# A change to a kernel

A Trainium2 kernel in Tile. Each change is traced through the code before it is run; then its result is given, and at the end why.

## The inputs

The reference program's inputs, by name, type and shape:

~~~text
L0_attn_x: float32 [16, 256, 128]
L0_attn_W_qkv: float32 [128, 384]
L0_attn_ln_gamma: float32 [8]
L0_attn_ln_beta: float32 [8]
L0_attn_W_proj: float32 [128, 128]
L0_attn_b_proj: float32 [128]
L0_ffn_Wqkv: float32 [6, 128, 3072]
L0_ffn_q_scale: float32 [6, 64]
L0_ffn_k_scale: float32 [6, 64]
L0_ffn_Wo: float32 [6, 1024, 128]
L0_ffn_ln_g: float32 [6, 128]
L0_ffn_ln_b: float32 [6, 128]
L0_ffn_W1: float32 [6, 128, 682]
L0_ffn_b1: float32 [6, 682]
L0_ffn_W2: float32 [6, 341, 128]
L0_ffn_b2: float32 [6, 128]
~~~

## The kernel

This version passes the check below.

~~~python
from contextlib import ExitStack
import numpy as np
import concourse.bass as bass
import concourse.tile as tile
from concourse import mybir
from concourse.masks import make_identity
from concourse._compat import with_exitstack
F32 = mybir.dt.float32
FR = mybir.dt.float32r
HP = mybir.dt.float16
BF = mybir.dt.bfloat16
AF = mybir.ActivationFunctionType
ALU = mybir.AluOpType
AX = mybir.AxisListType
PSUM = bass.MemoryType.PSUM
DEPTH = 6
LAYERS = 6
WB = 2
NV = 3
NSUM = 6
LAG_S, LAG_P, LAG_V, LAG_W = 1, 2, 3, 5
AT_P = tuple(c / 6 for c in range(6))
AT_E, AT_V, AT_W, AT_S = (0.2, 0.3), (0.1, 0.45), (0.47,), (0.72,)
AT_F = ((0.86,), (0.06, 0.74, 0.88), (0.03, 0.27, 0.8), (0.1, 0.35))
AT_L = 0.71
SECOND_GATE = 4
LOAD_AT = 6
LOAD_T = 10
SPLIT = (2, 3, 2, 1)
SPLIT0 = (2, 2, 2, 1, 1)
USE = dict(p=0, t=1, w=1, s=2, f=3)
USE_V = (1, 2)
LQ0, LH0, LS0, LO0, LN0 = 2, 4, 6, 7, 9
F0 = (0.3, 0.3, 0.6, 0.4, 0.6, 0.3)
NB = 16
NG = 4
GB = 4
H = 16
EPS = 1e-5
CHUNKS = ((0, 128), (128, 128), (256, 85))
SDIV = 16.0
QPRE = 2.0 / SDIV
KPRE = 4.0
MASK = 1e30
VPRE = 16.0
WOPRE = 64.0
WPRE = 64.0
W1PRE = 32.0
@with_exitstack
def kernel_body(
    ctx: ExitStack,
    tc: tile.TileContext,
    x_in,
    w0,
    g0,
    be0,
    wp0,
    bp0,
    wqkv,
    qsc,
    ksc,
    wo,
    lng,
    lnb,
    w1,
    b1,
    w2,
    b2,
    tabs,
    masks,
    out,
):
    nc = tc.nc
    V, S, G, T = nc.vector, nc.scalar, nc.gpsimd, nc.tensor
    dma = nc.sync.dma_start
    const = ctx.enter_context(tc.tile_pool(name="const", bufs=1))
    dpool = ctx.enter_context(tc.tile_pool(name="dram", bufs=1, space=bass.MemoryType.DRAM))
    ident = const.tile([128, 128], F32, name="ident")
    make_identity(nc, ident)
    onesm = const.tile([128, 128], F32, name="onesm")
    G.memset(onesm, 1.0 / 128.0)
    center = const.tile([128, 128], F32, name="center")
    V.tensor_tensor(center, ident, onesm, ALU.subtract)
    epst = const.tile([128, 1], F32, name="epst")
    G.memset(epst, EPS)
    tiny = const.tile([128, 1], F32, name="tiny")
    G.memset(tiny, 1e-36)
    xg = [const.tile([128, GB, 257], F32, name=f"xg{g}") for g in range(NG)]
    for g in range(NG):
        G.memset(xg[g][64:128, :, 0:1], 0.0)
    r1d = [dpool.tile([128, 8, 128], F32, name=f"r1d{g}") for g in range(NG)]
    wpool = ctx.enter_context(tc.tile_pool(name="wpool", bufs=1))
    w2s = [wpool.tile([128, 3, 128], F32, name=f"w2t{n}") for n in range(2)]
    b1s = [wpool.tile([128, 2, 3], F32, name=f"b1t{n}") for n in range(2)]
    for n in range(2):
        G.memset(w2s[n], 0.0)
        G.memset(b1s[n], 0.0)
    w1s = [wpool.tile([128, 2, 2, 384], HP, name=f"w1hl{n}") for n in range(2)]
    wos = [wpool.tile([128, 2, 8, 128], HP, name=f"wohl{n}") for n in range(2)]
    b2s = [wpool.tile([128, 1], F32, name=f"b2t{n}") for n in range(2)]
    wqs = [[wpool.tile([128, 2, 512], HP, name=f"wqkv{k}_{n}") for n in range(6)] for k in range(2)]
    tqs = {}
    class Tl:
        pass
    last_pe = []
    def here(made):
        if last_pe:
            tc.add_manual_dep(
                made.ins,
                last_pe[0].name,
                mybir.DependencyInfo(mybir.DependencyClass.NoSync, mybir.DependencyReason.DATA),
                reason="plan",
            )
    def fetch(*args):
        here(dma(*args))
    def wraw():
        return wpool.tile([128, 512], F32, name="wraw", bufs=2)
    def halves(dst, raw, by):
        here(S.activation(dst[:, 0], raw, AF.Copy, scale=by))
        here(V.scalar_tensor_tensor(dst[:, 1], raw, by, dst[:, 0], ALU.mult, ALU.subtract))
    def column(dst, src):
        fetch(dst, src.rearrange("(f o) -> f o", o=1))
    class Piece:
        def __init__(self, load, *steps):
            self.load, self.steps = load, steps
    def piece_qkv(i, n):
        h = Tl()
        def load():
            h.raw = wraw()
            fetch(h.raw, wqkv[i][:, n * 512 : n * 512 + 512])
        return Piece(load, lambda: halves(wqs[i % 2][n], h.raw, WPRE))
    def piece_wo(i, hb):
        h = Tl()
        m = slice(hb * 4, hb * 4 + 4)
        def load():
            h.raw = wraw().rearrange("p (m c) -> p m c", c=128)
            fetch(h.raw, wo[i][:, m])
        return Piece(load, lambda: halves(wos[i % 2][:, :, m], h.raw, WOPRE))
    def piece_tq(i):
        h = Tl()
        def load():
            h.tab = wraw().rearrange("p (s j f g d) -> p s j f g d", s=2, j=2, f=2, g=2)
            fetch(h.tab, tabs)
            h.rep = wpool.tile([128, 2, 64], F32, name="rep", bufs=1)
            for s, src in ((0, qsc), (1, ksc)):
                fetch(h.rep[:, s], src[i].partition_broadcast(128))
        def step(s):
            if s == 0:
                tqs[i] = wpool.tile([128, 2, 2, 2, 2, 32], F32, name="tq", bufs=2)
            tq = tqs[i]
            rep = h.rep[:, s].rearrange("p (f o d) -> p f o d", f=2, o=1).to_broadcast([128, 2, 2, 32])
            for pt in range(2):
                here(V.tensor_tensor(tq[:, s, pt], h.tab[:, s, pt], rep, ALU.mult))
        return Piece(load, lambda: step(0), lambda: step(1))
    def piece_w1(i, t, bank, mm):
        h = Tl()
        w1hl, b1t = w1s[i % 2], b1s[i % 2]
        def load():
            h.gb = wpool.tile([128, 2], F32, name="gb", bufs=2)
            column(h.gb[:, 0:1], lng[i])
            column(h.gb[:, 1:2], lnb[i])
            h.raw = wraw()
            G.memset(h.raw[:, 341:384], 0.0)
            fetch(h.raw[:, 0:341], w1[i][:, t * 341 : t * 341 + 341])
            for n, (a, k) in enumerate(CHUNKS):
                column(b1t[0:k, t, n : n + 1], b1[i][t * 341 + a : t * 341 + a + k])
        def shift():
            pm = bank()
            for n in range(3):
                mm(pm[:, n : n + 1], h.raw[:, n * 128 : n * 128 + 128], h.gb[:, 1:2], start=(n == 0), stop=(n == 2))
            V.tensor_tensor(b1t[:, t], b1t[:, t], pm[:, 0:3], ALU.add)
            if t == 0:
                V.tensor_scalar(b1t[:, 0], b1t[:, 0], W1PRE, None, ALU.mult)
            here(V.tensor_scalar(h.raw[:, 0:384], h.raw[:, 0:384], h.gb[:, 0:1], None, ALU.mult))
        def centre():
            pm = bank()
            mm(pm[:, 0:384], center, h.raw[:, 0:384], start=True, stop=True)
            S.copy(h.raw[:, 0:384], pm[:, 0:384])
            halves(w1hl[:, :, t], h.raw[:, 0:384], W1PRE)
        return Piece(load, shift, centre)
    def piece_w2(i):
        w2t = w2s[i % 2]
        def load():
            for n, (a, k) in enumerate(CHUNKS):
                fetch(w2t[0:k, n], w2[i][a : a + k])
            column(b2s[i % 2], b2[i])
        return Piece(load, lambda: here(V.tensor_scalar(w2t, w2t, 1.0 / W1PRE, None, ALU.mult)))
    def weights(i, bank, mm):
        pieces = [piece_qkv(i, n) for n in range(6)] + [piece_wo(i, hb) for hb in range(2)] + [piece_tq(i)]
        pieces += [piece_w1(i, t, bank, mm) for t in range(2)] + [piece_w2(i)]
        pieces[0].load()
        yield
        for k, one in enumerate(pieces):
            for n, step in enumerate(one.steps):
                if n == len(one.steps) - 1 and k + 1 < len(pieces):
                    pieces[k + 1].load()
                step()
                yield
    S.preload_act_table_set("natural_log_exp_and_others")
    def merge(parts):
        todo = []
        for off, n, gen in parts:
            for c in range(n):
                todo.append(((c + off) / n, len(todo), gen))
        for _, _, gen in sorted(todo, key=lambda e: e[:2]):
            next(gen, None)
    def merge_at(parts):
        todo = [(at, k, gen) for k, (places, gen) in enumerate(parts) for at in places]
        for _, _, gen in sorted(todo, key=lambda e: e[:2]):
            next(gen, None)
    def pin(made):
        if last_pe:
            tc.add_manual_dep(
                made.ins,
                last_pe[0].name,
                mybir.DependencyInfo(mybir.DependencyClass.NoSync, mybir.DependencyReason.DATA),
                reason="pin",
            )
        last_pe[:] = [made.ins]
    before, opened = [], []
    def behind(made, *firsts):
        for first in firsts:
            tc.add_manual_dep(
                made.ins,
                first.name,
                mybir.DependencyInfo(mybir.DependencyClass.NoSync, mybir.DependencyReason.DATA),
                reason="table",
            )
    def tab(*args, **how):
        made = S.activation(*args, **how)
        if opened:
            behind(made, opened[-1])
        before.append(made.ins)
    def gelu(*args, first=False, **how):
        made = S.activation(*args, **how)
        if first:
            behind(made, *before)
            del before[:]
        else:
            behind(made, opened[-1])
        opened[:] = [made.ins]
        return made
    def mul(*args, **how):
        pin(T.matmul(*args, **how))
    def flip(*args):
        pin(T.transpose(*args))
    def first_attention(p1, p2, p3, pqp, psp0, pop, pyp, ptp=None):
        ptp = ptp or pyp
        def rsqrt(dst, src, scale):
            if dst.shape[1] != 128:
                S.activation(dst, src, AF.Ln, bias=epst, scale=scale)
                S.activation(dst, dst, AF.Exp, scale=-0.5)
                return
            n = dst.shape[1]
            a = p3.tile([128, n], F32, name=f"rqa{n}")
            b = p3.tile([128, n], F32, name=f"rqb{n}")
            V.tensor_scalar(b, src, scale, EPS, ALU.mult, ALU.add)
            S.activation(a, b, AF.Ln)
            S.activation(a, a, AF.Exp, scale=-0.5)
            V.tensor_tensor(b, b, a, ALU.mult)
            V.tensor_tensor(b, b, a, ALU.mult)
            V.tensor_scalar(b, b, -0.5, 1.5, ALU.mult, ALU.add)
            V.tensor_tensor(dst, b, a, ALU.mult)
        def row_stats(xt, pre):
            mu = p3.tile([128, 4], F32, name=f"{pre}mu")
            rs = p3.tile([128, 4], F32, name=f"{pre}rs")
            sq = p3.tile([128, 128], F32, name="sq0")
            for t in range(4):
                S.activation(sq, xt[:, t], AF.Copy, scale=-1.0 / 128.0, accum_out=mu[:, t : t + 1])
            for t in range(4):
                S.activation(sq, xt[:, t], AF.Square, bias=mu[:, t : t + 1], accum_out=rs[:, t : t + 1])
            rsqrt(rs, rs, 1.0 / 128.0)
            return mu, rs
        U = {}
        class Unit:
            pass
        def load_x(u):
            e = U[u] = Unit()
            e.xt = p3.tile([128, 4, 128], F32, name="xt", bufs=5)
            dma(e.xt, x_in[2 * u : 2 * u + 2].rearrange("b (j t) c -> t (b j) c", j=2))
        w0r = p1.tile([128, 384], F32, name="w0r", bufs=1)
        load_x(0)
        dma(w0r, w0)
        wp = p3.tile([128, 2, 128], F32, name="wp", bufs=1)
        for c in range(2):
            dma(wp[c * 64 : c * 64 + 64], wp0)
        gam = p1.tile([128, 8], F32, name="gam", bufs=1)
        bet = p1.tile([128, 8], F32, name="bet", bufs=1)
        bpt = p3.tile([128, 128], F32, name="bpt", bufs=1)
        dma(gam, g0.partition_broadcast(128))
        dma(bet, be0.partition_broadcast(128))
        dma(bpt, bp0.partition_broadcast(128))
        pm = pqp.tile([128, 512], F32, name="pq")
        T.matmul(pm[:, 0:384], onesm, w0r, start=True, stop=True)
        V.tensor_tensor(w0r, w0r, pm[:, 0:384], ALU.subtract)
        w3 = w0r[:, 0:256].rearrange("p (h d) -> p h d", d=8)
        wm = p1.tile([128, 32], F32, name="wm", bufs=1)
        V.tensor_reduce(wm, w3, AX.X, ALU.add)
        V.tensor_scalar(wm, wm, 0.125, None, ALU.mult)
        V.tensor_tensor(w3, w3, wm.unsqueeze(2).to_broadcast([128, 32, 8]), ALU.subtract)
        w0hl = p1.tile([128, 2, 384], FR, name="w0hl", bufs=1)
        V.tensor_copy(w0hl[:, 0], w0r)
        V.tensor_tensor(w0hl[:, 1], w0r, w0hl[:, 0].bitcast(F32), ALU.subtract)
        NV0 = 12
        v0 = [p3.tile([128, 2, 8, 18], HP, name=f"v0_{t}", bufs=1) for t in range(NV0)]
        for t in range(NV0):
            G.memset(v0[t][:, 0, :, 16:18], 1.0)
            G.memset(v0[t][:, 1, :, 16:18], 0.0)
        def stage_load(u):
            if u:
                load_x(u)
            e = U[u]
            _, e.rs = row_stats(e.xt, "a")
            e.rv = p1.tile([128, 4], F32, name="rv")
            V.tensor_scalar(e.rv, e.rs, VPRE, None, ALU.mult)
            yield
            e.xnt = p1.tile([128, 2, 4, 128], FR, name="xnt")
            pt = ptp.tile([128, 4, 128], F32, name="pt" if ptp is not pyp else "py")
            for t in range(4):
                T.transpose(pt[:, t], e.xt[:, t], ident)
            S.copy(e.xnt[:, 0], pt)
            V.tensor_tensor(e.xnt[:, 1], pt, e.xnt[:, 0].bitcast(F32), ALU.subtract)
            G.tensor_tensor(e.xt, e.xt, bpt.unsqueeze(1).to_broadcast([128, 4, 128]), ALU.add)
            yield
        def stage_qkv(u):
            e = U[u]
            e.qk = p1.tile([128, 4, 256], F32, name="qk")
            for t in range(4):
                pq = pqp.tile([128, 512], F32, name="pq")
                for n, (a, b) in enumerate(((0, 0), (0, 1), (1, 0))):
                    T.matmul(pq[:, 0:384], e.xnt[:, a, t], w0hl[:, b], start=(n == 0), stop=(n == 2))
                S.activation(e.qk[:, t], pq[:, 0:256], AF.Copy, scale=e.rs[:, t : t + 1])
                v = v0[(4 * u + t) % NV0]
                pv = pq[:, 256:384].rearrange("p (m e) -> p m e", m=8)
                rv = e.rv[:, t : t + 1]
                S.activation(v[:, 0, :, 0:16], pv, AF.Copy, scale=rv)
                V.scalar_tensor_tensor(v[:, 1, :, 0:16], pv, rv, v[:, 0, :, 0:16], ALU.mult, ALU.subtract)
                yield
            qk3 = e.qk.rearrange("p t (h d) -> p (t h) d", d=8)
            sq = p1.tile([128, 128, 8], F32, name="sqk")
            S.activation(sq, qk3, AF.Square)
            sm = p1.tile([128, 128], F32, name="sm")
            V.tensor_reduce(sm, sq, AX.X, ALU.add)
            rsqrt(sm, sm, 0.125)
            V.tensor_tensor(qk3, qk3, sm.unsqueeze(2).to_broadcast([128, 128, 8]), ALU.mult)
            G.tensor_tensor(qk3, qk3, gam.unsqueeze(1).to_broadcast([128, 128, 8]), ALU.mult)
            G.tensor_tensor(qk3, qk3, bet.unsqueeze(1).to_broadcast([128, 128, 8]), ALU.add)
            yield
        def stage_heads(u):
            e = U[u]
            e.hl = []
            for s in range(2):
                src = e.qk[:, :, s * 128 : s * 128 + 128].rearrange("p t (h d) -> p t h d", d=8)
                hl = p1.tile([128, 4, 16, 4, 8], HP, name=f"hl{s}")
                for t in range(4):
                    hi, lo = hl[:, t, :, 0], hl[:, t, :, 2 if s else 1]
                    S.copy(hi, src[:, t])
                    G.tensor_tensor(lo, src[:, t], hi, ALU.subtract)
                    if s:
                        V.tensor_copy(hl[:, t, :, 1:4:2], hl[:, t, :, 0:3:2])
                    else:
                        V.tensor_copy(hl[:, t, :, 2:4], hl[:, t, :, 0:2])
                tr = p2.tile([128, 4, 4, 128], HP, name=f"tr{s}")
                nc.sync.dma_start_transpose(
                    tr.rearrange("p t i q -> p (t i) q"), hl.rearrange("p t h a d -> p (t h a d)")
                )
                e.hl.append(tr)
                yield
        def stage_soft(u, n2):
            e = U[u]
            p0 = p2.tile([128, 2, 8, 128], F32, name="p0")
            for n in range(2):
                t = 2 * n2 + n
                for jj in range(2):
                    ps = psp0.tile([128, 4, 2, 64], F32, name="ps")
                    for i in range(4):
                        for c in range(2):
                            cols = slice(64 * c, 64 * c + 64)
                            for vp in range(2):
                                r = slice(64 * jj + 32 * vp, 64 * jj + 32 * vp + 32)
                                T.matmul(
                                    ps[64 * vp : 64 * vp + 64, i, c],
                                    e.hl[0][r, t, i, cols],
                                    e.hl[1][r, t, i, cols],
                                    start=True,
                                    stop=True,
                                )
                    nm = p2.tile([128, 8], F32, name="nm0", bufs=4)
                    psf = ps.rearrange("p i c k -> p (i c) k")
                    V.tensor_reduce(nm, psf, AX.X, ALU.max)
                    V.tensor_tensor(
                        p0[:, n, 4 * jj : 4 * jj + 4].rearrange("p i (c k) -> p (i c) k", c=2),
                        psf,
                        nm.unsqueeze(2).to_broadcast([128, 8, 64]),
                        ALU.subtract,
                    )
                    yield
            e.pt = {}
            for n in range(2):
                pf = p0[:, n]
                S.activation(pf, pf, AF.Exp)
                ph = p2.tile([128, 2, 8, 128], HP, name="ph")
                S.copy(ph[:, 0], pf)
                G.tensor_tensor(ph[:, 1], pf, ph[:, 0], ALU.subtract)
                e.pt[n] = p3.tile([128, 16, 128], HP, name="pt0", bufs=3)
                nc.sync.dma_start_transpose(e.pt[n], ph.rearrange("p l m k -> p (l m k)"))
                yield
        def stage_out(u, n2):
            e = U[u]
            for n in range(2):
                t = 2 * n2 + n
                pt0 = e.pt[n]
                v = v0[(4 * u + t) % NV0]
                o0 = p3.tile([128, 2, 8, 8], F32, name="o0")
                for c in range(2):
                    r = slice(64 * c, 64 * c + 64)
                    po = pop.tile([128, 8, 18], F32, name="po")
                    for gm in range(8):
                        p = gm % 4 * 2 + gm // 4
                        for q, (a, b) in enumerate(((0, 0), (0, 1), (1, 0))):
                            T.matmul(po[:, p], pt0[r, a * 8 + gm], v[r, b, p], start=(q == 0), stop=(q == 2))
                    rc = p3.tile([128, 8], F32, name="rc0")
                    V.reciprocal(rc, po[:, :, 16])
                    for hp in range(2):
                        h = slice(64 * hp, 64 * hp + 64)
                        V.tensor_tensor(
                            o0[h, c],
                            po[h, :, hp * 8 : hp * 8 + 8],
                            rc[h].unsqueeze(2).to_broadcast([64, 8, 8]),
                            ALU.mult,
                        )
                yield
                py = pyp.tile([128, 512], F32, name="py")
                T.transpose(py[:, 0:128], o0.rearrange("p c a b -> p (c a b)"), ident)
                ot0 = p3.tile([128, 128], F32, name="ot0")
                S.copy(ot0, py[:, 0:128])
                py = pyp.tile([128, 512], F32, name="py")
                for c in range(2):
                    r = slice(64 * c, 64 * c + 64)
                    for hp in range(2):
                        T.matmul(
                            py[r, 0:128],
                            ot0[r, hp * 64 : hp * 64 + 64],
                            wp[r, hp],
                            start=(hp == 0),
                            stop=(hp == 1),
                        )
                V.scalar_tensor_tensor(e.xt[:, t], py[:, 0:128], 1.0 / VPRE, e.xt[:, t], ALU.mult, ALU.add)
                yield
        def stage_norm(u):
            e = U[u]
            g, hb = divmod(u, 2)
            dma(r1d[g][:, 4 * hb : 4 * hb + 4], e.xt)
            mu, rs = row_stats(e.xt, "b")
            xn = p3.tile([128, 4, 128], F32, name="xn")
            V.tensor_tensor(mu, mu, rs, ALU.mult)
            for t in range(4):
                S.activation(xn[:, t], e.xt[:, t], AF.Identity, bias=mu[:, t : t + 1], scale=rs[:, t : t + 1])
            yield
            pt = ptp.tile([128, 4, 128], F32, name="pt" if ptp is not pyp else "py")
            for t in range(4):
                T.transpose(pt[:, t], xn[:, t], ident)
            pb = pt.rearrange("p (b j) t -> p b (j t)", j=2)
            S.copy(xg[g][0:64, 2 * hb : 2 * hb + 2, 0:256], pb[0:64])
            S.copy(xg[g][64:128, 2 * hb : 2 * hb + 2, 1:257], pb[64:128])
            yield
        NU = 8
        first_weights = weights(0, lambda: pqp.tile([128, 512], F32, name="pq"), T.matmul)
        for k in range(2 * NU + LN0):
            parts = []
            for lag, step, off, n, stage in (
                (0, 2, F0[0], 2, stage_load),
                (LH0, 2, F0[1], 2, stage_heads),
                (LQ0, 2, F0[2], 5, stage_qkv),
                (LS0, 1, F0[3], 6, stage_soft),
                (LO0, 1, F0[4], 4, stage_out),
                (LN0, 2, F0[5], 2, stage_norm),
            ):
                m, n2 = divmod(k - lag, 2)
                if 0 <= m < NU and (step == 1 or n2 == 0):
                    parts.append((off, n, stage(m, n2) if step == 1 else stage(m)))
            merge(parts)
            if LAYERS and LOAD_AT <= k:
                next(first_weights, None)
        for _ in first_weights:
            pass
    with ExitStack() as st:
        fas = [st.enter_context(tc.tile_pool(name=f"fa{n}", bufs=2)) for n in range(3)]
        fps = [
            st.enter_context(tc.tile_pool(name=f"fp{n}", bufs=k, space=PSUM)) for n, k in enumerate(SPLIT0)
        ]
        first_attention(*fas, *fps)
    banks = [ctx.enter_context(tc.tile_pool(name=f"bank{n}", bufs=k, space=PSUM)) for n, k in enumerate(SPLIT)]
    def bank(kind):
        n = USE.get(kind, kind)
        return banks[n].tile([128, 512], F32, name=f"bank{n}")
    front = ctx.enter_context(tc.tile_pool(name="front", bufs=WB))
    keep = ctx.enter_context(tc.tile_pool(name="keep", bufs=1))
    work = ctx.enter_context(tc.tile_pool(name="work", bufs=WB))
    identh = keep.tile([128, 128], HP, name="identh")
    V.tensor_copy(identh, ident)
    identb = keep.tile([128, 128], BF, name="identb")
    V.tensor_copy(identb, ident)
    maskf = keep.tile([128, 2, 64], F32, name="maskf")
    dma(maskf, masks)
    maskb = keep.tile([128, 2, 64], BF, name="maskb")
    V.tensor_copy(maskb, maskf)
    vbs = [keep.tile([128, 2, 8, 65], F32, name=f"vb{n}") for n in range(NV)]
    for n in range(NV):
        G.memset(vbs[n][:, :, :, 64:65], WPRE / VPRE)
    vw0 = [keep.tile([128, 8, 65], F32, name=f"vw0_{n}") for n in range(4)]
    for n in (0, 2):
        G.memset(vw0[n], 0.0)
    tiles = {}
    total = LAYERS * 32
    def stage_x(t):
        i, r = divmod(t, 32)
        g, r = divmod(r, 8)
        b, j = divmod(r, 2)
        d = tiles[t] = Tl()
        d.t, d.i, d.g, d.b, d.j = t, i, g, b, j
        if j == 0:
            xhl = front.tile([128, 2, 2, 4, 32], HP, name="xhl", bufs=2)
            xb = xg[g][:, b, 0:256].rearrange("p (j w t) -> p j w t", j=2, w=4)[:, :, ::-1]
            S.copy(xhl[:, 0], xb)
            G.tensor_tensor(xhl[:, 1], xb, xhl[:, 0], ALU.subtract)
            d.xhl = xhl.rearrange("p a j s t -> p a j (s t)")
        else:
            d.xhl = tiles[t - 1].xhl
    turns = []
    def turn(k):
        for f in turns[:k]:
            f()
        del turns[:k]
    def turned(src, dst, mb):
        hold = []
        def one(m):
            if m == 0:
                hold.append(bank("t").rearrange("p (m q) -> p m q", q=128))
            flip(hold[0][:, m], src(m), ident)
            if m == 3:
                to = dst
                if isinstance(dst, Tl):
                    if mb == 0:
                        dst.pt = work.tile([128, 8, 128], F32, name="pt", bufs=1)
                    to = dst.pt
                S.copy(to[:, mb * 4 : mb * 4 + 4], hold[0])
        turns.extend((lambda m=m: one(m)) for m in range(4))
    def project(d, n):
        pp = bank("p")
        for q, (a, c) in enumerate(((0, 0), (0, 1), (1, 0))):
            mul(pp, d.xhl[:, a, d.j], wqs[d.i % 2][n][:, c], start=(q == 0), stop=(q == 2))
            turn(2 if q == 1 else 1)
        return pp
    def stage_p(t):
        d = tiles[t]
        tq = tqs[d.i]
        d.nat = {}
        for s in (1, 0):
            r = front.tile([128, 16], F32, name="r", bufs=3)
            mcs = []
            for hb in range(2):
                pp = project(d, 2 * s + hb)
                p4 = pp.rearrange("p (h f d) -> p h f d", f=2, d=32)
                prod = front.tile([128, 8, 2, 2, 32], F32, name="mc", bufs=2)
                V.tensor_tensor(
                    prod,
                    p4.unsqueeze(3).to_broadcast([128, 8, 2, 2, 32]),
                    tq[:, s, d.j].unsqueeze(1).to_broadcast([128, 8, 2, 2, 32]),
                    ALU.mult,
                )
                mc = front.tile([128, 8, 64], F32, name="sum", bufs=NSUM)
                m2 = prod.rearrange("p h f g d -> p h f (g d)")
                sq = front.tile([128, 8, 64], F32, name="sq")
                S.activation(sq, pp.rearrange("p (h d) -> p h d", d=64), AF.Square)
                V.tensor_reduce(r[:, hb * 8 : hb * 8 + 8], sq, AX.X, ALU.add)
                G.tensor_tensor(mc, m2[:, :, 0], m2[:, :, 1], ALU.add)
                mcs.append(mc)
                if hb == 0:
                    yield
            tab(r, r, AF.Ln, bias=tiny)
            tab(r, r, AF.Exp, scale=-0.5)
            G.tensor_scalar(r, r, 1e12 / WPRE, None, ALU.min)
            for hb in range(2):
                mc = mcs[hb]
                rb = r[:, hb * 8 : hb * 8 + 8]
                G.tensor_tensor(mc, mc, rb.unsqueeze(2).to_broadcast([128, 8, 64]), ALU.mult)
            d.nat[s] = mcs
            yield
        d.vb = vb = vbs[t % NV]
        for hb in range(2):
            pp = project(d, 4 + hb)
            S.copy(
                vb[:, :, hb * 4 : hb * 4 + 4, 0:64],
                pp.rearrange("p (m a d) -> p a m d", a=2, d=64),
            )
            if hb == 0:
                yield
        d.v31 = work.tile([128, 8, 65], F32, name="v31", bufs=3)
        d.vw2 = work.tile([128, 8, 65], F32, name="vw2", bufs=3)
        d.vw0 = vw0[t % 4]
        dma(d.v31[64:128], vb[0:64, 1])
        dma(d.v31[0:64], vb[64:128, 0])
        for a in range(2):
            dma(d.vw2[64 * a : 64 * a + 64], vb[32:96, a])
            dma(d.vw0[64 * a : 64 * a + 32], vb[96:128, a])
            if d.j:
                dma(d.vw0[64 * a + 32 : 64 * a + 64], tiles[t - 1].vb[0:32, a])
        yield
    def line_up(t):
        if 0 <= t - LAG_S < total:
            d = tiles[t - LAG_S]
            d.kt = front.tile([128, 8, 128], F32, name="kt", bufs=3)
            d.qt = front.tile([128, 8, 128], F32, name="qt", bufs=2)
            for s, dst in ((1, d.kt), (0, d.qt)):
                for hb in range(2):
                    nat = d.nat[s][hb].rearrange("p (m a) d -> p m (a d)", a=2)
                    turned(lambda m, nat=nat: nat[:, m], dst, hb)
        if 0 <= t - LAG_P < total:
            d = tiles[t - LAG_P]
            for mb in range(2):
                turned(lambda m, mb=mb: d.p[:, mb * 4 + m].rearrange("p a k -> p (a k)"), d, mb)
    def stage_s(t):
        d = tiles[t]
        pss = []
        for a in range(2):
            ps = bank("s").rearrange("p (m k) -> p m k", k=64)
            mul(
                ps,
                identb,
                maskb[:, d.j].unsqueeze(1).to_broadcast([128, 8, 64]),
                start=True,
                stop=False,
                skip_group_check=True,
            )
            pss.append(ps)
        for m in range(8):
            for s in range(4):
                for a in range(2):
                    r = slice(64 * a, 64 * a + 64)
                    q = slice(32 * s, 32 * s + 32)
                    n = 2 if s < 3 else 1
                    mul(
                        pss[a][q, m, 0 : 32 * n],
                        d.qt[r, m, q],
                        d.kt[r, m, 32 * s : 32 * s + 32 * n],
                        start=False,
                        stop=False,
                        skip_group_check=True,
                    )
                if s == 3 and d.j:
                    for a in range(2):
                        r = slice(64 * a, 64 * a + 64)
                        mul(
                            pss[a][q, m, 32:64],
                            d.qt[r, m, q],
                            tiles[t - 1].kt[r, m, 0:32],
                            start=False,
                            stop=False,
                            skip_group_check=True,
                        )
        nms = []
        for a in range(2):
            nm = work.tile([128, 8], HP, name="nm", bufs=4)
            V.tensor_reduce(nm, pss[a], AX.X, ALU.max, negate=True)
            nms.append(nm)
        d.scores = pss, nms
        yield
    def stage_e(t):
        d = tiles[t]
        pss, nms = d.scores
        d.p = work.tile([128, 8, 2, 64], F32, name="p", bufs=1)
        for a in range(2):
            mul(
                pss[a],
                identh,
                nms[a].unsqueeze(2).to_broadcast([128, 8, 64]),
                start=False,
                stop=True,
                skip_group_check=True,
            )
            tab(d.p[:, :, a], pss[a], AF.Exp, scale=SDIV)
            yield
    def drain():
        for c in range(6):
            if len(turns) > 4 * (5 - c):
                turn(4)
            yield
    def stage_v(t):
        d = tiles[t]
        ohl = work.tile([128, 2, 8, 2, 64], HP, name="ohl", bufs=2)
        vv = {
            (0, 0): d.vb[:, 0],
            (2, 1): d.vb[:, 1],
            (0, 1): d.v31,
            (2, 0): d.v31,
            (1, 0): d.vw2,
            (1, 1): d.vw2,
            (3, 0): d.vw0,
            (3, 1): d.vw0,
        }
        for mb in range(2):
            po = [bank(USE_V[mb])[:, 0:260].rearrange("p (m d) -> p m d", d=65) for a in range(2)]
            for m in range(4):
                for s in range(4):
                    for a in range(2):
                        r = slice(64 * a, 64 * a + 64)
                        q = slice(32 * s, 32 * s + 32)
                        mm = mb * 4 + m
                        mul(po[a][q, m], d.pt[r, mm, q], vv[s, a][r, mm], start=True, stop=True)
            of = work.tile([128, 4, 2, 64], F32, name="of", bufs=2)
            for a in range(2):
                rc = work.tile([128, 4], F32, name="rc", bufs=4)
                V.reciprocal(rc, po[a][:, :, 64])
                V.tensor_tensor(
                    of[:, :, a], po[a][:, :, 0:64], rc.unsqueeze(2).to_broadcast([128, 4, 64]), ALU.mult
                )
            h = slice(mb * 4, mb * 4 + 4)
            S.copy(ohl[:, 0, h], of)
            G.tensor_tensor(ohl[:, 1, h], of, ohl[:, 0, h], ALU.subtract)
            if mb:
                d.ot = work.tile([128, 2, 8, 128], HP, name="ot", bufs=2)
                nc.sync.dma_start_transpose(
                    d.ot.rearrange("p l m q -> p (l m) q"), ohl.rearrange("p l m a d -> p (l m a d)")
                )
            yield
    def stage_w(t):
        d = tiles[t]
        py = bank("w")
        n = 0
        for m in range(8):
            for l, e in ((0, 0), (0, 1), (1, 0)):
                mul(py[:, 0:128], wos[d.i % 2][:, e, m], d.ot[:, l, m], start=(n == 0), stop=(n == 23))
                n += 1
        yv = py[:, 0:128].rearrange("p (s t) -> p s t", t=32)
        for a in range(2):
            r = slice(64 * a, 64 * a + 64)
            c0 = 128 * d.j + a
            xv = xg[d.g][r, d.b, c0 : c0 + 128].rearrange("p (w t) -> p w t", t=32)[:, ::-1]
            V.scalar_tensor_tensor(xv, yv[r], 1.0 / (VPRE * WOPRE), xv, ALU.mult, ALU.add)
        yield
    def emit_out(b, nb):
        g, k = divmod(b, GB)
        n = 2 * nb
        pool, name, bufs = (front, "sum", NSUM) if b >= NB - 2 else (work, "of", 2)
        r1 = pool.tile([128, 4, 128], F32, name=name, bufs=bufs)[:, 0:n]
        dma(r1, r1d[g][:, 2 * k : 2 * k + n])
        pool, name, bufs = (front, "sum", NSUM) if b >= NB - 2 else (work, "gt", 1)
        yt = pool.tile([128, 12 if name == "gt" else 4, 128], F32, name=name, bufs=bufs)[:, 0:n]
        for a in range(2):
            r = slice(64 * a, 64 * a + 64)
            pm = bank("p")[:, 0:256].rearrange("p (t c) -> p t c", c=64)[:, 0:n]
            for t in range(n):
                c0 = t % 2 * 128 + a
                flip(pm[:, t], xg[g][r, k + t // 2, c0 : c0 + 128], ident[r, r])
            V.tensor_tensor(yt[:, :, r], pm, r1[:, :, r], ALU.add)
        dma(out[b : b + nb].rearrange("b (j t) c -> t (b j) c", j=2), yt)
    def stage_f(i, b, nb):
        last = i == LAYERS - 1
        final = b + nb == NB
        b1t, w2t, b2t = b1s[i % 2], w2s[i % 2], b2s[i % 2]
        w = 256 * nb
        turn = []
        def psum():
            turn.append(0)
            kind = "ptsf"[len(turn) % 4] if last and final else "t" if len(turn) == SECOND_GATE else "f"
            return bank(kind)[:, 0:w]
        g, k = divmod(b, GB)
        xhl = work.tile([128, 2, 512], HP, name="xnhl", bufs=1)[:, :, 0:w]
        gt = work.tile([128, 3, 512], F32, name="gt", bufs=1)[:, :, 0:w]
        xf = gt[:, 1]
        src, sq = xg[g][:, k : k + nb, 0:256], gt[:, 0]
        pm = psum()
        mul(pm.rearrange("p (b t) -> p b t", b=nb), center, src, start=True, stop=True)
        S.activation(sq, pm, AF.Square)
        yield
        pm = psum()
        mul(pm, onesm, sq, start=True, stop=True)
        tab(sq, pm, AF.Ln, bias=epst)
        tab(sq, sq, AF.Exp, scale=-0.5)
        V.tensor_tensor(
            xf.rearrange("p (b t) -> p b t", b=nb), src, sq.rearrange("p (b t) -> p b t", b=nb), ALU.mult
        )
        S.copy(xhl[:, 0], xf)
        V.tensor_tensor(xhl[:, 1], xf, xhl[:, 0], ALU.subtract)
        yield
        def proj(t, n):
            pm = psum()
            for q, (a, c) in enumerate(((0, 0), (0, 1), (1, 0))):
                mul(pm, w1s[i % 2][:, c, t, n * 128 : n * 128 + 128], xhl[:, a], start=(q == 0), stop=(q == 2))
            return pm
        for n in range(3):
            pm = proj(1, n)
            gi = gelu(
                gt[:, n], pm, AF.Gelu, first=(n == 0), bias=b1t[:, 1, n : n + 1], scale=1.0 / W1PRE
            )
            if n == 2 and not (last and final):
                with tc.issue_after(gi.ins), tc.high_priority():
                    S.preload_act_table_set("natural_log_exp_and_others")
            yield
        for n in range(3):
            pm = proj(0, n)
            V.scalar_tensor_tensor(gt[:, n], pm, b1t[:, 0, n : n + 1], gt[:, n], ALU.add, ALU.mult)
            yield
        pm = psum()
        for n in range(3):
            mul(pm, w2t[:, n], gt[:, n], start=(n == 0), stop=(n == 2))
        yv = pm.rearrange("p (b t) -> p b t", b=nb)
        for a in range(2):
            r = slice(64 * a, 64 * a + 64)
            xv = xg[g][r, k : k + nb, a : a + 256]
            V.scalar_tensor_tensor(xv, yv[r], b2t[r], xv, ALU.add, ALU.add)
        if last:
            emit_out(b, nb)
        yield
    ffn = load = None
    for t in range(total + LAG_W if LAYERS else 0):
        if t == 0:
            stage_x(0)
        if t + 1 < total:
            stage_x(t + 1)
        line_up(t)
        parts = []
        if t >= total:
            parts.append((AT_P, drain()))
        for lag, places, stage in (
            (0, AT_P, stage_p),
            (LAG_P, AT_E, stage_e),
            (LAG_V, AT_V, stage_v),
            (LAG_W, AT_W if t < total + 3 else (0.05,), stage_w),
            (LAG_S, AT_S, stage_s),
        ):
            if 0 <= t - lag < total:
                parts.append((places, stage(t - lag)))
        f = t - LAG_W - 3
        if f == total - 4:
            parts.append(([0.3 + c / 13 for c in range(9)], stage_f(LAYERS - 1, NB - 2, 2)))
        elif 0 <= f < total - 4:
            if f % 4 == 0:
                ffn = stage_f(f // 32, f // 4 % 8 * 2, 2)
            parts.append((AT_F[f % 4] if f < total - 7 else AT_P, ffn))
        if t < total and t // 32 + 1 < LAYERS and t % 32 >= LOAD_T and t % 4 != 1:
            if t % 32 == LOAD_T:
                load = weights(t // 32 + 1, lambda: bank("f"), mul)
            parts.append(((AT_L,), load))
        merge_at(parts)
    if not LAYERS:
        for hg in range(2 * NG):
            emit_out(2 * hg, 2)
def _constants():
    f = np.float32
    half = np.arange(0, 64, 2, dtype=f)
    inv_freq = (f(1.0) / np.power(f(10000.0), (half / f(64)).astype(f))).astype(f)
    t = np.arange(256, dtype=f)
    ang = (t[:, None] * inv_freq[None, :]).astype(f)
    cos = np.cos(ang.astype(np.float64))
    sin = np.sin(ang.astype(np.float64))
    base = ((half + f(0.4 * 64)) / f(1.4 * 64)).astype(f).astype(np.float64)
    power = ((t - 128) / 16).astype(np.float64)
    scale = base[None, :] ** power[:, None]
    tabs = np.zeros((128, 2, 2, 2, 2, 32), f)
    order = np.concatenate([np.arange(32 * w, 32 * w + 32) for w in (3, 2, 1, 0)])
    for pt in range(2):
        rows = pt * 128 + order
        for s in range(2):
            m = scale[rows] * QPRE if s == 0 else KPRE / scale[rows]
            tabs[:, s, pt, 0, 0] = tabs[:, s, pt, 1, 1] = cos[rows] * m
            tabs[:, s, pt, 0, 1] = sin[rows] * m
            tabs[:, s, pt, 1, 0] = -sin[rows] * m
    i = np.arange(32)[:, None]
    k = np.arange(32)[None, :]
    both = np.concatenate([k > i, k < i], 1)
    first = np.concatenate([k > i, k < 32 + 0 * i], 1)
    masks = np.stack([np.concatenate([both] * 3 + [last]) for last in (first, both)], 1)
    return {"tabs": tabs, "masks": np.where(masks, -MASK, 0.0).astype(f)}
_INS = [
    "L0_attn_x",
    "L0_attn_W_qkv",
    "L0_attn_ln_gamma",
    "L0_attn_ln_beta",
    "L0_attn_W_proj",
    "L0_attn_b_proj",
    "L0_ffn_Wqkv",
    "L0_ffn_q_scale",
    "L0_ffn_k_scale",
    "L0_ffn_Wo",
    "L0_ffn_ln_g",
    "L0_ffn_ln_b",
    "L0_ffn_W1",
    "L0_ffn_b1",
    "L0_ffn_W2",
    "L0_ffn_b2",
]
_OUTS = [((16, 256, 128), "float32")]
def kernel(**inputs):
    import concourse.bacc as _bacc
    from concourse.bass_utils import run_bass_kernel_spmd as _run
    nc = _bacc.Bacc("TRN2", target_bir_lowering=False, num_devices=1)
    arrays, args = {}, []
    def add(name, a):
        a = np.ascontiguousarray(a)
        arrays[name] = a
        args.append(nc.dram_tensor(name, a.shape, mybir.dt.from_np(a.dtype), kind="ExternalInput").ap())
    for name in _INS:
        a = np.asarray(inputs[name])
        if name == "L0_attn_W_proj":
            a = a.reshape(8, 2, 8, 128).transpose(0, 2, 1, 3).reshape(64, 2, 128)
        if name == "L0_ffn_Wo":
            a = a.reshape(DEPTH, 8, 128, 128).transpose(0, 2, 1, 3)
        add(f"in_{name}_dram", a)
    for name, a in _constants().items():
        add(f"const_{name}_dram", a)
    for i, (shape, dtype) in enumerate(_OUTS):
        dt = mybir.dt.from_np(np.dtype(dtype))
        args.append(nc.dram_tensor(f"out_{i}_dram", shape, dt, kind="ExternalOutput").ap())
    with tile.TileContext(nc, schedule_with_timeline_sim=True) as tc:
        kernel_body(tc, *args)
    r = _run(nc, [arrays], core_ids=[0])
    got = tuple(r.results[0][f"out_{i}_dram"] for i in range(len(_OUTS)))
    return got[0]
~~~

## The check

Each version is built for the chip and then run in the instruction-level simulator with its race detector on. The run must end, and the outputs must be finite and agree with the reference within bounds. A version can fail by a data race, a semaphore race, a deadlock, NaN or inf, wrong values, a read of memory that it has not written, or a refusal by the build. The simulator fills memory that was never written with NaN and refuses most reads of bytes that still belong to an earlier tile. Tile gives a tile its slot at its first write; tiles of one tag take their slots in the order in which the code first writes them, while other ready work may be reordered; a deadlock over slots is found when the kernel is built.

## Change 1, to the kernel above

~~~diff
--- before.py
+++ after.py
@@ -77,6 +77,8 @@
     dpool = ctx.enter_context(tc.tile_pool(name="dram", bufs=1, space=bass.MemoryType.DRAM))
     ident = const.tile([128, 128], F32, name="ident")
     make_identity(nc, ident)
+    identh = const.tile([128, 128], HP, name="identh")
+    V.tensor_copy(identh, ident)
     onesm = const.tile([128, 128], F32, name="onesm")
     G.memset(onesm, 1.0 / 128.0)
     center = const.tile([128, 128], F32, name="center")
@@ -254,19 +256,19 @@
             n = dst.shape[1]
             a = p3.tile([128, n], F32, name=f"rqa{n}")
             b = p3.tile([128, n], F32, name=f"rqb{n}")
-            V.tensor_scalar(b, src, scale, EPS, ALU.mult, ALU.add)
+            G.tensor_scalar(b, src, scale, EPS, ALU.mult, ALU.add)
             S.activation(a, b, AF.Ln)
             S.activation(a, a, AF.Exp, scale=-0.5)
-            V.tensor_tensor(b, b, a, ALU.mult)
-            V.tensor_tensor(b, b, a, ALU.mult)
-            V.tensor_scalar(b, b, -0.5, 1.5, ALU.mult, ALU.add)
-            V.tensor_tensor(dst, b, a, ALU.mult)
+            G.tensor_tensor(b, b, a, ALU.mult)
+            G.tensor_tensor(b, b, a, ALU.mult)
+            G.tensor_scalar(b, b, -0.5, 1.5, ALU.mult, ALU.add)
+            G.tensor_tensor(dst, b, a, ALU.mult)
         def row_stats(xt, pre):
             mu = p3.tile([128, 4], F32, name=f"{pre}mu")
             rs = p3.tile([128, 4], F32, name=f"{pre}rs")
             sq = p3.tile([128, 128], F32, name="sq0")
-            for t in range(4):
-                S.activation(sq, xt[:, t], AF.Copy, scale=-1.0 / 128.0, accum_out=mu[:, t : t + 1])
+            V.tensor_reduce(mu, xt, AX.X, ALU.add)
+            G.tensor_scalar(mu, mu, -1.0 / 128.0, None, ALU.mult)
             for t in range(4):
                 S.activation(sq, xt[:, t], AF.Square, bias=mu[:, t : t + 1], accum_out=rs[:, t : t + 1])
             rsqrt(rs, rs, 1.0 / 128.0)
@@ -290,6 +292,8 @@
         dma(gam, g0.partition_broadcast(128))
         dma(bet, be0.partition_broadcast(128))
         dma(bpt, bp0.partition_broadcast(128))
+        for g in (gam, bet):
+            G.tensor_scalar(g, g, SDIV**-0.5, None, ALU.mult)
         pm = pqp.tile([128, 512], F32, name="pq")
         T.matmul(pm[:, 0:384], onesm, w0r, start=True, stop=True)
         V.tensor_tensor(w0r, w0r, pm[:, 0:384], ALU.subtract)
@@ -312,7 +316,7 @@
             e = U[u]
             _, e.rs = row_stats(e.xt, "a")
             e.rv = p1.tile([128, 4], F32, name="rv")
-            V.tensor_scalar(e.rv, e.rs, VPRE, None, ALU.mult)
+            G.tensor_scalar(e.rv, e.rs, VPRE, None, ALU.mult)
             yield
             e.xnt = p1.tile([128, 2, 4, 128], FR, name="xnt")
             pt = ptp.tile([128, 4, 128], F32, name="pt" if ptp is not pyp else "py")
@@ -352,14 +356,11 @@
             for s in range(2):
                 src = e.qk[:, :, s * 128 : s * 128 + 128].rearrange("p t (h d) -> p t h d", d=8)
                 hl = p1.tile([128, 4, 16, 4, 8], HP, name=f"hl{s}")
+                hi, lo = (slice(0, 2), slice(2, 4)) if s else (slice(0, 3, 2), slice(1, 4, 2))
                 for t in range(4):
-                    hi, lo = hl[:, t, :, 0], hl[:, t, :, 2 if s else 1]
-                    S.copy(hi, src[:, t])
-                    G.tensor_tensor(lo, src[:, t], hi, ALU.subtract)
-                    if s:
-                        V.tensor_copy(hl[:, t, :, 1:4:2], hl[:, t, :, 0:3:2])
-                    else:
-                        V.tensor_copy(hl[:, t, :, 2:4], hl[:, t, :, 0:2])
+                    two = src[:, t].unsqueeze(2).to_broadcast([128, 16, 2, 8])
+                    S.copy(hl[:, t, :, hi], two)
+                    G.tensor_tensor(hl[:, t, :, lo], two, hl[:, t, :, hi], ALU.subtract)
                 tr = p2.tile([128, 4, 4, 128], HP, name=f"tr{s}")
                 nc.sync.dma_start_transpose(
                     tr.rearrange("p t i q -> p (t i) q"), hl.rearrange("p t h a d -> p (t h a d)")
@@ -383,24 +384,32 @@
                                     e.hl[0][r, t, i, cols],
                                     e.hl[1][r, t, i, cols],
                                     start=True,
-                                    stop=True,
+                                    stop=False,
+                                    skip_group_check=True,
                                 )
-                    nm = p2.tile([128, 8], F32, name="nm0", bufs=4)
+                    nm = p2.tile([128, 8], HP, name="nm0", bufs=4)
                     psf = ps.rearrange("p i c k -> p (i c) k")
-                    V.tensor_reduce(nm, psf, AX.X, ALU.max)
-                    V.tensor_tensor(
+                    V.tensor_reduce(nm, psf, AX.X, ALU.max, negate=True)
+                    T.matmul(
+                        psf,
+                        identh,
+                        nm.unsqueeze(2).to_broadcast([128, 8, 64]),
+                        start=False,
+                        stop=True,
+                        skip_group_check=True,
+                    )
+                    S.activation(
                         p0[:, n, 4 * jj : 4 * jj + 4].rearrange("p i (c k) -> p (i c) k", c=2),
                         psf,
-                        nm.unsqueeze(2).to_broadcast([128, 8, 64]),
-                        ALU.subtract,
+                        AF.Exp,
+                        scale=SDIV,
                     )
                     yield
             e.pt = {}
             for n in range(2):
                 pf = p0[:, n]
-                S.activation(pf, pf, AF.Exp)
                 ph = p2.tile([128, 2, 8, 128], HP, name="ph")
-                S.copy(ph[:, 0], pf)
+                V.tensor_copy(ph[:, 0], pf)
                 G.tensor_tensor(ph[:, 1], pf, ph[:, 0], ALU.subtract)
                 e.pt[n] = p3.tile([128, 16, 128], HP, name="pt0", bufs=3)
                 nc.sync.dma_start_transpose(e.pt[n], ph.rearrange("p l m k -> p (l m k)"))
@@ -412,23 +421,23 @@
                 pt0 = e.pt[n]
                 v = v0[(4 * u + t) % NV0]
                 o0 = p3.tile([128, 2, 8, 8], F32, name="o0")
+                po = pop.tile([128, 2, 8, 18], F32, name="po")
                 for c in range(2):
                     r = slice(64 * c, 64 * c + 64)
-                    po = pop.tile([128, 8, 18], F32, name="po")
                     for gm in range(8):
                         p = gm % 4 * 2 + gm // 4
                         for q, (a, b) in enumerate(((0, 0), (0, 1), (1, 0))):
-                            T.matmul(po[:, p], pt0[r, a * 8 + gm], v[r, b, p], start=(q == 0), stop=(q == 2))
-                    rc = p3.tile([128, 8], F32, name="rc0")
-                    V.reciprocal(rc, po[:, :, 16])
-                    for hp in range(2):
-                        h = slice(64 * hp, 64 * hp + 64)
-                        V.tensor_tensor(
-                            o0[h, c],
-                            po[h, :, hp * 8 : hp * 8 + 8],
-                            rc[h].unsqueeze(2).to_broadcast([64, 8, 8]),
-                            ALU.mult,
-                        )
+                            T.matmul(po[:, c, p], pt0[r, a * 8 + gm], v[r, b, p], start=(q == 0), stop=(q == 2))
+                rc = p3.tile([128, 2, 8], F32, name="rc0")
+                V.reciprocal(rc, po[:, :, :, 16])
+                for hp in range(2):
+                    h = slice(64 * hp, 64 * hp + 64)
+                    V.tensor_tensor(
+                        o0[h],
+                        po[h, :, :, hp * 8 : hp * 8 + 8],
+                        rc[h].unsqueeze(3).to_broadcast([64, 2, 8, 8]),
+                        ALU.mult,
+                    )
                 yield
                 py = pyp.tile([128, 512], F32, name="py")
                 T.transpose(py[:, 0:128], o0.rearrange("p c a b -> p (c a b)"), ident)
@@ -497,8 +506,6 @@
     front = ctx.enter_context(tc.tile_pool(name="front", bufs=WB))
     keep = ctx.enter_context(tc.tile_pool(name="keep", bufs=1))
     work = ctx.enter_context(tc.tile_pool(name="work", bufs=WB))
-    identh = keep.tile([128, 128], HP, name="identh")
-    V.tensor_copy(identh, ident)
     identb = keep.tile([128, 128], BF, name="identb")
     V.tensor_copy(identb, ident)
     maskf = keep.tile([128, 2, 64], F32, name="maskf")
~~~

### Trace

1. The hunks in order.
- `identh` is built in `const` next to `ident`; its copy in `keep` goes.
- `rsqrt`: the 128-wide arithmetic on `a`, `b`, `dst` moves from V to G.
- `row_stats`: `mu` comes from a V reduce and a G scale instead of four S copies.
- `gam` and `bet` are scaled by `SDIV**-0.5`.
- `e.rv` moves to G.
- `stage_heads`: two broadcast writes per `t` fill `hl` instead of three writes.
- `stage_soft`: score matmuls become `stop=False`; `nm` is fp16 and negated; a matmul with `identh` and `start=False` adds it in the `ps` bank; S takes `Exp` with `scale=SDIV` from PSUM; `ph[:, 0]` is copied by V.
- `stage_out`: the two `po` tiles become one `[128, 2, 8, 18]`; `rc0` doubles.

2. `identh`: `V.tensor_copy(identh, ident)` follows `make_identity(nc, ident)`, and `stage_soft` and `stage_e` both find the name in the enclosing `kernel_body`. It is 256 bytes per partition, gained in one pool and lost in another. It is written before any read, so this is sound.

3. `rsqrt` on G: GpSimd may not touch PSUM, so are all operands in SBUF? The branch needs `dst.shape[1] == 128`, which only `rsqrt(sm, sm, 0.125)` meets. `sm` is from `p1`, and `a`, `b` are from `p3`, all SBUF. `G.tensor_scalar(g, g, ...)`, `mu` and `e.rv` are SBUF too. Values: `b*a*a*-0.5 + 1.5`, times `a`, is the same Newton step. Tile tracks the engine crossings.

4. `row_stats`: the reduce of `xt` `[128, 4, 128]` over X gives `[128, 4]`, then times -1/128. The former accumulation gave -sum/128. `mu` is fully written before `bias=mu[:, t : t + 1]`. Equal.

5. Scaling: `gam` and `bet` both carry 1/4, so q and k each carry 1/4 and the score 1/16. `Exp` uses `scale=SDIV` = 16, which restores it. The loop name `g` does not leak into `stage_norm`, which sets `g, hb = divmod(u, 2)` itself.

6. `hl` slots. Before, s=0: slot 0 hi, 1 lo, then 2:4 copies 0:2, giving hi, lo, hi, lo. After: hi at `slice(0, 3, 2)` = 0, 2 and lo at 1, 3. Before, s=1: 0 hi, 2 lo, 1 and 3 copy 0 and 2, giving hi, hi, lo, lo. After: 0:2 hi, 2:4 lo. All four slots are written before the transpose, with shapes `[128, 16, 2, 8]` on both sides. Same layout.

7. `stage_soft`, the accumulation. `ps` `[128, 4, 2, 64]` fp32 is 512 words, 2048 bytes, exactly one bank. Does each score block keep its written bit until the `identh` matmul? The Trainium skill's PSUM page states that a matmul with the first flag clears the bits, not the data, over the whole 2 KiB bank on each 32-partition quadrant it writes, and then sets bits only for its own columns.

8. The loop by hand, vp=0 (partitions 0-63, quadrants 0 and 1), every matmul with `start=True`:
- i=0, c=0 writes columns 0-63; bits 0-63 set.
- i=0, c=1 writes 64-127; the whole bank's bits are cleared first, so only 64-127 are set. Columns 0-63 keep their data with clear bits.
- i=2, c=0 (middle) writes 256-319; only those bits are set.
- i=3, c=1 (last) writes 448-511; only those are set.
For vp=1 (quadrants 2 and 3) the same holds. The vp=0 and vp=1 clears do not meet, since the quadrants differ.

9. The reduce reads data, not bits, so `nm` = -max is right for all eight groups. Then `T.matmul(psf, identh, nm..., start=False, stop=True)` covers all 512 columns. Where the bit is clear it overwrites: columns 0-447 become -max alone. Only columns 448-511 become score - max. `skip_group_check=True` changes no flag.

10. Could the clear in the simulator be narrower than a bank? In the printed code `shift` writes three single columns with `start=(n == 0)`; columns 1 and 2 come out right only if the first matmul clears the bits of the bank beyond its own column, because earlier `pq` matmuls set them. `stage_s` likewise opens with one full-bank `start=True` mask and writes every score with `start=False`. Both fit the bank-wide clear.

11. The consequence: in seven of eight groups, every k holds the same `exp(-16 * max)`, so after `V.reciprocal(rc, po[:, :, :, 16])` the weights are uniform over 64 keys. Is this NaN or inf? The exponent is minus the row's largest score, which is normally positive and modest for normalised q and k of width 8; the row sum is 64 equal positive numbers. The result is finite but is a plain average of v, not attention. It feeds `e.xt`, so `r1d`, `xg` and the output all carry the error.

12. Operand legality: fp16 `nm` and `identh` match; fp16 max with `negate=True` also appears in `stage_e`'s input. Moving size is 512, output one bank. `Exp` reads PSUM and writes SBUF. `p0` is fully written over jj=0, 1 for each n before `pf` is copied.

13. `po` merged: 2*8*18*4 = 1152 bytes, inside one bank. Groups over `q` run one at a time, so no group is open when another's first flag clears bits. `o0[h]` and `rc[h].unsqueeze(3)` are both `[64, 2, 8, 8]`. A concern remains: c=0 uses rows 0-63 and c=1 rows 64-127, and both now write all four quadrants of one bank. The skill's PSUM page says different row tiles must not write one bank at the same time, and Tile gives two TensorE writes only queue order. At the change from c=0 to c=1 that is a hazard on the chip. Whether the race detector models two row tiles on one engine is not shown by the printed lines.

14. Weighing. The lost scores of step 9 are certain on every schedule and far beyond any tolerance. The row-tile conflict of step 13 is possible and would show as a race if detected. Space, names and G operands raise nothing. The forecast is a run that ends with finite values disagreeing with the reference.

Verdict before the run: it gives wrong values (chance of passing: 8 in 100).

### Result

The version failed with a data race.

~~~text
PsumBankConflict: PSUM bank conflict (core 0): PE WRITE(po_595) and the earlier PE WRITE(po_595) both use PSUM bank 4, partitions 0-31, and nothing orders them: the earlier instruction is PE instruction #367 and engine PE is only synchronized with PE instructions through #267. PSUM collision: two Tensor Engine matmuls from different row tiles (stationary operands at SBUF partitions 0 and 64, tiling mode 64x128) write the same PSUM bank quadrant (partitions 0-127 and 0-127) without ordering. The PE array runs different row tiles of one tiling mode concurrently; on trn2 this is NRT error 1004 (PSUM_COLLISION) at 4 or more fp32 columns per matmul and silently wrong sums at 1-2 columns.
Prior Instruction I-619 :  PE Matmult out=[dt.float32@po_595_set+126:[[288, 128], [1, 18]]] in=[dt.float16@v0_0_166_set+126:[[288, 64], [1, 18]], dt.float16@pt0_547_set+1920:[[2048, 64], [1, 128]]] start_tensor_calc=False stop_tensor_calc=True tile_size=(64, 128) tile_position=(0, 0) ldweights=False 
Current Instruction I-620 :  PE Matmult out=[dt.float32@po_595_set+144:[[288, 128], [1, 18]]] in=[dt.float16@v0_0_166_set+18432:[[288, 64], [1, 18]], dt.float16@pt0_547_set+131072:[[2048, 64], [1, 128]]] start_tensor_calc=True stop_tensor_calc=False tile_size=(64, 128) tile_position=(64, 0) ldweights=False 
~~~

## Trying a fix

Step 13 found it: I-619 ends `c=0` at row tile (0, 0), `po_595` offset 126; I-620 starts `c=1` at (64, 0), offset 144, in bank 4. Each `c` needs its own `po` bank. Steps 8 and 9 name a second fault, the repeated `start=True`, mended too.

~~~diff
--- before.py
+++ after.py
@@ -384,5 +384,5 @@
                                     e.hl[0][r, t, i, cols],
                                     e.hl[1][r, t, i, cols],
-                                    start=True,
+                                    start=(i == 0 and c == 0),
                                     stop=False,
                                     skip_group_check=True,
@@ -422,21 +422,21 @@
                 v = v0[(4 * u + t) % NV0]
                 o0 = p3.tile([128, 2, 8, 8], F32, name="o0")
-                po = pop.tile([128, 2, 8, 18], F32, name="po")
                 for c in range(2):
                     r = slice(64 * c, 64 * c + 64)
+                    po = pop.tile([128, 8, 18], F32, name="po")
                     for gm in range(8):
                         p = gm % 4 * 2 + gm // 4
                         for q, (a, b) in enumerate(((0, 0), (0, 1), (1, 0))):
-                            T.matmul(po[:, c, p], pt0[r, a * 8 + gm], v[r, b, p], start=(q == 0), stop=(q == 2))
-                rc = p3.tile([128, 2, 8], F32, name="rc0")
-                V.reciprocal(rc, po[:, :, :, 16])
-                for hp in range(2):
-                    h = slice(64 * hp, 64 * hp + 64)
-                    V.tensor_tensor(
-                        o0[h],
-                        po[h, :, :, hp * 8 : hp * 8 + 8],
-                        rc[h].unsqueeze(3).to_broadcast([64, 2, 8, 8]),
-                        ALU.mult,
-                    )
+                            T.matmul(po[:, p], pt0[r, a * 8 + gm], v[r, b, p], start=(q == 0), stop=(q == 2))
+                    rc = p3.tile([128, 8], F32, name="rc0")
+                    V.reciprocal(rc, po[:, :, 16])
+                    for hp in range(2):
+                        h = slice(64 * hp, 64 * hp + 64)
+                        V.tensor_tensor(
+                            o0[h, c],
+                            po[h, :, hp * 8 : hp * 8 + 8],
+                            rc[h].unsqueeze(2).to_broadcast([64, 8, 8]),
+                            ALU.mult,
+                        )
                 yield
                 py = pyp.tile([128, 512], F32, name="py")
~~~

Each `po` again holds one row tile, and `pop` has two banks for the two live tiles. In `ps`, the first matmul of each `vp` clears the bits of its own two quadrants; the others overwrite clear columns, so the `identh` matmul adds everywhere. The new risk is that these disjoint columns rely on issue order, as the three columns in `shift` already do. Bank and SBUF totals do not grow, so a pass is likely. Chance of passing: 85 in 100.

The patched version passed the check.

The pass confirms that giving each `c` its own `po` bank removes the reported conflict, which cures that fault; the patched version was not run on a chip. It gives up the merged tile: one reciprocal and two multiplies serve each half again instead of both, and `rc0` is per half. The run ended with right values, but the `start=(i == 0 and c == 0)` hunk was not tested alone.

## Why change 1 failed

Two TensorE matmuls from different row tiles of one tiling mode may not write one PSUM bank quadrant unordered. The Trainium skill's PSUM page and the message both state it. The passing kernel was protected because it allocated `po` inside the c loop: two live tiles never share a bank, and `pop` had two.

The fault is real on the chip too: the message gives error 1004 at 4 or more fp32 columns per matmul, and these matmuls write 18.

The trace in hindsight. Step 13 found the hazard and its rule, then left it open: "Whether the race detector models two row tiles on one engine is not shown". Step 14 called it only "possible". Yet the check counts a PSUM bank conflict as a race, and in every `n` trip the c=1 matmuls follow the c=0 matmuls into one bank with no wait. A detector of missing order needs no unlucky timing, and it acts before outputs are compared. The printed loop was enough to rank it first.

On the lost scores, steps 7 to 9 stand by the code and the first-flag rule: with `start=True` on each block, columns 0-447 would lose their scores. The patched version does not have this, since it clears once per vp. The wrong values themselves were not run to their end, and step 11's claim that the result stays finite is likely, not shown.

To carry over. When PSUM tiles written from different row slices of the operands are merged, check that row tiles of one tiling mode keep separate banks, or that a wait orders their matmuls, wherever their output quadrants coincide, and count the missing order as a certain race rather than one of timing.
